# A change to a kernel

A Trainium2 kernel in raw Bass. Each change is traced through the code before it is run; then its result is given, and at the end why.

## The inputs

From the reference program:

~~~python
kernel_name = 'mk_adaln_ffn_d1_seqx_r4_040c91'
~~~

The reference program's inputs, by name, type and shape:

~~~text
x: float32 [8, 256, 512]
cond_2048: float32 [8, 512]
L0_cond_coupling: float32 [512, 512]
L0_cond_bias: float32 [512]
L0_ffn_SU_ug: float32 [512]
L0_ffn_SU_dp: float32 [2048]
L0_ffn_Wscale_ug: float32 [4096]
L0_ffn_Wscale_dp: float32 [512]
L0_ffn_W_up: float32 [2048, 512]
L0_ffn_W_gate: float32 [2048, 512]
L0_ffn_W_down: float32 [512, 2048]
~~~

## The kernel

This version passes the check below.

~~~python
from contextlib import ExitStack
import numpy as np
import concourse.bass as bass
from concourse import mybir
F32 = mybir.dt.float32
F16 = mybir.dt.float16
BF16 = mybir.dt.bfloat16
ALU = mybir.AluOpType
ACT = mybir.ActivationFunctionType
AX = mybir.AxisListType
P = 128
B = 8
T = 256
N = 512
INTER = 2048
KT = N // P
IT = INTER // P
SW = KT * B
HW = SW // 2
DT = 0.01
EPSILON = 0.08
ALPHA = 0.7
BETA = 0.8
CLAMP = 20.0
S = 64.0
A = [DT / 2, DT / 2, DT, DT / 6]
P_SHIFT = ALPHA / BETA
_E, _Z = EPSILON * DT, EPSILON * BETA * DT
P_SELF = -_Z + _Z ** 2 / 2 - _Z ** 3 / 6 + _Z ** 4 / 24
P_FROM = [_E / 6 * (1 - _Z + _Z ** 2 / 2 - _Z ** 3 / 4), _E / 6 * (2 - _Z + _Z ** 2 / 2),
          _E / 6 * (2 - _Z), _E / 6]
AQ = [A[3], A[0], A[1], A[2]]
BASE = [float(np.float32(AQ[0] / a)) for a in A[:3]]
BASE_EXCESS = BASE[0] + 2 * BASE[1] + 2 * BASE[2] - 1
assert float(np.float32(BASE_EXCESS)) == BASE_EXCESS
BODY_STEPS = 2
SLOTS = 4 * BODY_STEPS
ROWS = 256
RT = ROWS // P
CHUNK_STEPS = ROWS // B
CHUNKS = T // CHUNK_STEPS
BODIES = CHUNK_STEPS // BODY_STEPS
assert BODIES == IT
GU_SHARE = [5, 5, 5, 4, 5, 0, 0, 0]
DOWN_SLOTS = [5, 5, 6, 6, 7, 7]
FILL_SLOTS = [3, 5, 6, 7]
assert sum(GU_SHARE) == 2 * 3 * KT
FP16_TOP = 1024.0
V_BIAS, V_SUUG, V_WUP, V_WGATE, V_SUDP, V_COLS = 0, 4, 8, 24, 40, 56
def build(nc, x_state, x_rows, cond, coupling, w_up, w_gate, w_down, vectors, ws_down, hadamard,
          identity, out):
    with ExitStack() as ctx:
        def sb(name, shape, dt=F32):
            return ctx.enter_context(nc.sbuf_tensor(name, shape, dt))
        def sem(name):
            return ctx.enter_context(nc.semaphore(name))
        raw = sb("raw", [P, IT * N])
        c_raw = raw[:, 0:KT * N]
        c_hi = sb("c_hi", [P, KT, N], F16)
        c_lo = sb("c_lo", [P, KT, N], F16)
        wu_hi = sb("wu_hi", [P, KT * INTER], F16)
        wu_lo = sb("wu_lo", [P, KT * INTER], F16)
        wg_hi = sb("wg_hi", [P, KT * INTER], F16)
        wg_lo = sb("wg_lo", [P, KT * INTER], F16)
        wd_buf = sb("wd_buf", [P, IT * N])
        wd_parts = wd_buf[:, :].bitcast(F16)
        wd_hi = wd_parts[:, 0:IT * N]
        wd_lo = wd_parts[:, IT * N:2 * IT * N]
        vec = sb("vec", [P, V_COLS])
        h128 = sb("h128", [P, P])
        ident = sb("ident", [P, P])
        ones = sb("ones", [1, P])
        wsd_row = sb("wsd_row", [1, N])
        wsd_all = sb("wsd_all", [P, N])
        had_p = sb("had_p", [P, KT, P], F16)
        had_m = sb("had_m", [P, KT, P], F16)
        peak = sb("peak", [P, 2])
        top = sb("top", [1, 4])
        unscale = sb("unscale", [P, 2])
        wscale = sb("wscale", [P, 2])
        dpeak = sb("dpeak", [P, IT])
        dunscale = sb("dunscale", [P, IT])
        dscale = sb("dscale", [P, IT])
        gscale = sb("gscale", [P, IT])
        uscale = sb("uscale", [P, IT])
        utmp = sb("utmp", [P, 2, IT])
        warm = sb("warm", [P, 1])
        bias = sb("bias", [P, KT])
        track = sb("track", [P, (T + 2) * SW])
        drive = track[:, SW:]
        gu_raw = [track[:, 0:KT * INTER], wd_buf[:, 0:KT * INTER]]
        q_parts = track[:, :].bitcast(F16)
        t_parts = sb("t_parts", [P, KT, 2, B], F16)
        t_full = sb("t_full", [P, SW])
        r = sb("r", [P, 4, SW])
        r_clip = sb("r_clip", [P, SW])
        q_cond = sb("q_cond", [P, SW])
        q_sq = sb("q_sq", [P, 4, SW])
        fq = sb("fq", [P, 4, SW])
        base_push = sb("base_push", [P, 4, SW])
        r_acc = sb("r_acc", [P, 2, SW])
        acc_push = sb("acc_push", [P, SW])
        p = sb("p", [P, 3, SW])
        p_raw = sb("p_raw", [P, SW])
        p_decay = sb("p_decay", [P, 3, SW])
        p_drive = sb("p_drive", [P, 3, SW])
        p_move = sb("p_move", [P, 3, SW])
        p_part = sb("p_part", [P, 5, SW])
        p_acc = sb("p_acc", [P, 4, SW])
        push = sb("push", [P, 4, SW])
        xh_hi = sb("xh_hi", [P, 2, KT * ROWS], F16)
        xh_lo = sb("xh_lo", [P, 2, KT * ROWS], F16)
        xh_hi_f = xh_hi[:, :, :].rearrange("p a b -> p (a b)")
        xh_lo_f = xh_lo[:, :, :].rearrange("p a b -> p (a b)")
        sil = sb("sil", [P, ROWS])
        hid = sb("hid", [P, ROWS])
        hid_hi = sb("hid_hi", [P, ROWS], BF16)
        hid_lo = sb("hid_lo", [P, ROWS], BF16)
        x_res = sb("x_res", [P, RT, N])
        y_sb = sb("y_sb", [P, RT, N])
        rec = ctx.enter_context(nc.psum_tensor("rec", [P, 3 * 512], F32))
        prod = [rec[:, o:o + 512].rearrange("p (s c) -> p s c", s=2) for o in (0, 1024)]
        sum_full = [rec[:, o:o + 768].rearrange("p (s c) -> p c s", s=3)[:, 0:HW, :]
                    for o in (0, 768)]
        b_full = rec[:, 512:1024].rearrange("p (h c) -> p h c", h=2)[:, :, 0:HW]
        def halves(ap):
            return ap.rearrange("p (h c) -> p h c", h=2)
        def half(ap, x):
            return ap[:, x * HW:(x + 1) * HW]
        ps_gate, ps_up, ps_had, ps_y0, ps_y1 = [
            ctx.enter_context(nc.psum_tensor(n, [P, 512], F32))
            for n in ("ps_gate", "ps_up", "ps_had", "ps_y0", "ps_y1")]
        ps_y = [ps_y0, ps_y1]
        vec_in, had_in, ident_in, cond_in, drive_in, wsd_in = [
            sem(n) for n in ("vec_in", "had_in", "ident_in", "cond_in", "drive_in", "wsd_in")]
        c_in, gu_in, down_in, peaks_found, peaks_turned, top_found, top_spread, scale_set, \
            unscale_set, w_hi_split, w_lo_split = [
                sem(n) for n in ("c_in", "gu_in", "down_in", "peaks_found", "peaks_turned", "top_found",
                                 "top_spread", "scale_set", "unscale_set", "w_hi_split",
                                 "w_lo_split")]
        gu_in = [gu_in, sem("gate_in")]
        fly_add, fly_sub, wd_rotated, wd_scaled, d_unscale_set, d_scale_set, wd_hi_split, \
            wd_lo_split = [
                sem(n) for n in ("fly_add", "fly_sub", "wd_rotated", "wd_scaled", "d_unscale_set",
                                 "d_scale_set", "wd_hi_split", "wd_lo_split")]
        c_hi_split, c_lo_split, ones_set, wsd_spread, wsd_set, had_set, drive_set, scales_step, \
            table_warm, bias_set = [
                sem(n) for n in ("c_hi_split", "c_lo_split", "ones_set", "wsd_spread", "wsd_set",
                                 "had_set", "drive_set", "scales_step", "table_warm",
                                 "bias_set")]
        def sem_set(name, *shape):
            if not shape:
                return sem(name)
            return [sem_set(f"{name}_{i}", *shape[1:]) for i in range(shape[0])]
        r_ready, thi_ready, tfull_ready, tlo_ready, prod_ready = [
            sem_set(n, 4, 2) for n in ("r_ready", "thi_ready", "tfull_ready", "tlo_ready",
                                       "prod_ready")]
        sq_ready, fq_ready, bpush_ready, bfull_ready, ppart_ready, pacc_ready, push_ready = [
            sem_set(n, 4) for n in ("sq_ready", "fq_ready", "bpush_ready", "bfull_ready",
                                    "ppart_ready", "pacc_ready", "push_ready")]
        pdecay_ready, pdrive_ready, pmove_ready, pnext_ready = [
            sem_set(n, 3) for n in ("pdecay_ready", "pdrive_ready", "pmove_ready", "pnext_ready")]
        rclip_ready, acc1_ready, acc2_ready, accpush_ready, pself_ready, praw_ready, p_ready, \
            qhi_ready, qlo_ready = [
                sem(n) for n in ("rclip_ready", "acc1_ready", "acc2_ready", "accpush_ready",
                                 "pself_ready", "praw_ready", "p_ready", "qhi_ready",
                                 "qlo_ready")]
        had_done, xhi_ready, xlo_ready, y_ready, x_in, out_done = [
            sem(n) for n in ("had_done", "xhi_ready", "xlo_ready", "y_ready", "x_in", "out_done")]
        gate_done, up_done, sil_ready, hid_ready, hidhi_ready, hidlo_ready, down_done = [
            sem(n) for n in ("gate_done", "up_done", "sil_ready", "hid_ready",
                             "hidhi_ready", "hidlo_ready", "down_done")]
        def butterfly(lv):
            src, dst = (raw, wd_buf) if lv % 2 == 0 else (wd_buf, raw)
            sv, dv = [v[:, :].rearrange("p (g a w) -> p g a w", a=2, w=(1 << lv) * N)
                      for v in (src, dst)]
            return dv[:, :, 0, :], dv[:, :, 1, :], sv[:, :, 0, :], sv[:, :, 1, :]
        block = ctx.enter_context(nc.Block())
        def step_counts(eng, n):
            counts = [n * BODY_STEPS + k + 1 for k in range(BODY_STEPS)]
            return counts if isinstance(n, int) else [eng.snap(c) for c in counts]
        def run_bodies(eng, body, idle=None, group=1):
            lead = 3 if group == 1 else 4
            def chunk(c, recur):
                one = isinstance(c, int) and c == 1
                body(c, 0, c * BODIES, recur, True, not one, not one, follows=False)
                body(c, 1, c * BODIES + 1, recur, False, True, not one, follows=True)
                for j in range(2, lead):
                    body(c, j, c * BODIES + j, recur, False, True, True, follows=True)
                with eng.Fori(0, (BODIES - lead) // group) as turn:
                    for k in range(group):
                        j = turn * group + (lead + k)
                        body(c, j, c * BODIES + j, recur, False, True, True, follows=k > 0)
            first = 0
            if group > 1:
                first = 1
                body(0, None, 0, True, False, False, False, follows=False)
            assert (BODIES - first) % group == 0 and (BODIES - lead) % group == 0
            with eng.Fori(0, (BODIES - first) // group) as turn:
                for k in range(group):
                    body(0, None, turn * group + (first + k), True, False, False, False, follows=k > 0)
            chunk(1, True)
            with eng.Fori(2, CHUNKS) as c:
                chunk(c, True)
            if idle:
                idle()
            chunk(CHUNKS, False)
            c = CHUNKS + 1
            body(c, 0, c * BODIES, False, False, True, True, follows=False)
            body(c, 1, c * BODIES + 1, False, False, False, True, follows=True)
            body(c, 2, c * BODIES + 2, False, False, False, False, follows=True)
        @block.sync
        def _(sp):
            sp.dma_start(vec[:, :], vectors).then_inc(vec_in, 16)
            sp.dma_start(q_cond[:, :], cond).then_inc(cond_in, 16)
            sp.dma_start(c_raw.rearrange("p (k n) -> p k n", k=KT),
                         coupling.rearrange("(k p) n -> p k n", p=P)).then_inc(c_in, 16)
            sp.dma_start(gu_raw[0].rearrange("p (k n) -> p k n", k=KT),
                         w_up.rearrange("(k p) n -> p k n", p=P)).then_inc(gu_in[0], 16)
            sp.dma_start(h128[:, :], hadamard).then_inc(had_in, 16)
            sp.dma_start(ident[:, :], identity).then_inc(ident_in, 16)
            sp.dma_start(wsd_row[:, :], ws_down).then_inc(wsd_in, 16)
            sp.dma_start(gu_raw[1].rearrange("p (k n) -> p k n", k=KT),
                         w_gate.rearrange("(k p) n -> p k n", p=P)).then_inc(gu_in[1], 16)
            sp.wait_ge(c_lo_split, 1)
            sp.dma_start(raw[:, :].rearrange("p (k n) -> p k n", k=IT),
                         w_down.rearrange("(k p) n -> p k n", p=P)).then_inc(down_in, 16)
            sp.wait_ge(w_lo_split, 1)
            sp.dma_start(drive[:, 0:T * SW], x_state).then_inc(drive_in, 16)
            def chunk_io(h, first):
                if not first:
                    sp.wait_ge(out_done, 16 * h)
                sp.dma_start(x_res[:, :, :],
                             x_rows[bass.ds(h * RT * P, RT * P), :].rearrange("(a p) n -> p a n", p=P)
                             ).then_inc(x_in, 16)
                sp.wait_ge(y_ready, RT * h + RT)
                sp.dma_start(out[bass.ds(h * RT * P, RT * P), :].rearrange("(a p) n -> p a n", p=P),
                             y_sb[:, :, :]).then_inc(out_done, 16)
            chunk_io(0, True)
            with sp.Fori(1, CHUNKS) as h:
                chunk_io(h, False)
            sp.wait_ge(out_done, 16 * CHUNKS)
        @block.scalar
        def _(act):
            act.wait_ge(ones_set, 2)
            act.activation(warm[:, :], warm[:, :], ACT.Silu).then_inc(table_warm, 1)
            for i, hi in enumerate((wu_hi, wg_hi)):
                act.wait_ge(scale_set, i + 1)
                act.activation(hi[:, :], gu_raw[i], ACT.Identity,
                               scale=wscale[:, i:i + 1]).then_inc(w_hi_split, 1)
            act.wait_ge(wsd_spread, 1)
            act.activation(wsd_all[:, :], ps_had[:, :], ACT.Copy).then_inc(wsd_set, 1)
            act.wait_ge(d_scale_set, 1)
            for i in range(IT):
                act.activation(wd_hi[:, i * N:(i + 1) * N], raw[:, i * N:(i + 1) * N], ACT.Identity,
                               scale=dscale[:, i:i + 1]).then_inc(wd_hi_split, 1)
            def q_high(now, at):
                act.wait_ge(rclip_ready, now)
                act.activation(q_parts[:, bass.ds(at, SW)], r_clip[:, :], ACT.Copy,
                               scale=AQ[0] / S).then_inc(qhi_ready, 1)
            def stage(s, now, at):
                i = s % 4
                for x in range(2):
                    act.wait_ge(r_ready[i][x], now)
                    act.activation(t_parts[:, 2 * x:2 * x + 2, 0, :],
                                   half(r[:, i, :], x).rearrange("p (k b) -> p k b", b=B),
                                   ACT.Tanh, scale=AQ[i] / S).then_inc(thi_ready[i][x], 1)
                for x in range(2):
                    act.activation(half(t_full[:, :], x), half(r[:, i, :], x), ACT.Tanh,
                                   scale=AQ[i] / S).then_inc(tfull_ready[i][x], 1)
                c = A[i] * EPSILON
                src = r[:, i, :]
                if i == 0:
                    act.wait_ge(rclip_ready, now)
                    src = r_clip[:, :]
                if i < 3:
                    act.activation(p_drive[:, i, :], src, ACT.Copy,
                                   scale=c * AQ[i]).then_inc(pdrive_ready[i], 1)
                    if i:
                        act.wait_ge(pnext_ready[i], now)
                    else:
                        act.wait_ge(p_ready, now)
                    act.activation(p_decay[:, i, :], p[:, i, :], ACT.Copy,
                                   scale=c * BETA).then_inc(pdecay_ready[i], 1)
                act.activation(p_part[:, i, :], src, ACT.Copy,
                               scale=P_FROM[i] * AQ[i]).then_inc(ppart_ready[i], 1)
                if i == 0:
                    act.activation(p_part[:, 4, :], p[:, 0, :], ACT.Copy,
                                   scale=P_SELF).then_inc(pself_ready, 1)
                if i == 1:
                    act.wait_ge(push_ready[0], now)
                    q_high(now, at)
            def ffn(c, j, n, s, had, gate, down):
                if down and s == 3:
                    act.wait_ge(hid_ready, n - 17)
                    act.wait_ge(down_done, n - 18)
                    act.activation(hid_hi[:, :], hid[:, :], ACT.Copy).then_inc(hidhi_ready, 1)
                if gate and s == 7:
                    act.wait_ge(gate_done, n - 16)
                    act.wait_ge(hid_ready, n - 17)
                    act.activation(sil[:, :], ps_gate[:, 0:ROWS], ACT.Silu,
                                   scale=gscale[:, bass.ds((n - 17) % IT, 1)]).then_inc(sil_ready, 1)
                if had and s in (2, 3):
                    x = s - 2
                    act.wait_ge(had_done, 2 * (c - 1) + x + 1)
                    act.activation(xh_hi_f[:, bass.ds((c - 1) % 2 * (KT * ROWS) + x * 2 * ROWS,
                                                      2 * ROWS)],
                                   ps_had[:, :], ACT.Copy).then_inc(xhi_ready, 1)
            def body(c, j, n, recur, had, gate, down, follows):
                if recur:
                    now = step_counts(act, n)
                    at = [c_ * 2 * SW for c_ in now]
                for s_ in range(SLOTS):
                    if recur:
                        stage(s_, now[s_ // 4], at[s_ // 4])
                    ffn(c, j, n, s_, had, gate, down)
            run_bodies(act, body, lambda: q_high(T + 1, (T + 1) * 2 * SW))
        @block.tensor
        def _(pe):
            pe.wait_ge(ident_in, 16)
            pe.wait_ge(ones_set, 1)
            for i in range(2):
                pe.wait_ge(peaks_found, i + 1)
                pe.transpose(ps_had[0:1, 0:P], peak[:, i:i + 1], ident[:, :]).then_inc(peaks_turned, 1)
                pe.wait_ge(top_found, i + 1)
                pe.matmul(ps_had[:, 0:1], ones[:, :], top[:, 2 * i + 1:2 * i + 2],
                          start=True, stop=True).then_inc(top_spread, 1)
            pe.wait_ge(wsd_in, 16)
            pe.wait_ge(unscale_set, 2)
            pe.matmul(ps_had[:, :], ones[:, :], wsd_row[:, :], start=True, stop=True).then_inc(wsd_spread, 1)
            pe.wait_ge(had_in, 16)
            pe.wait_ge(fly_add, 8)
            pe.wait_ge(fly_sub, 4)
            for i in range(IT):
                if i >= 2:
                    pe.wait_ge(wd_scaled, i - 1)
                pe.matmul([ps_gate, ps_up][i % 2][:, :], h128[:, :], raw[:, i * N:(i + 1) * N],
                          start=True, stop=True).then_inc(wd_rotated, 1)
            pe.wait_ge(wsd_set, 1)
            pe.wait_ge(had_set, 1)
            pe.wait_ge(c_lo_split, 1)
            pe.wait_ge(wd_lo_split, IT)
            def couple(w, x, m, moving, first=False, last=False):
                for a in m:
                    o = (a % 2) * B
                    for kt in (2 * x, 2 * x + 1):
                        done = pe.matmul(
                            prod[a // 2][:, 0:moving, o:o + B], w[:, kt, a * P:(a + 1) * P],
                            t_parts[:, kt, 0:moving, :], start=(first and a % 2 == 0 and kt == 0),
                            stop=(last and a % 2 == 1 and kt == KT - 1), skip_group_check=True)
                return done
            def stage(s, now):
                i = s % 4
                pe.wait_ge(thi_ready[i][0], now)
                couple(c_lo, 0, (0, 1), 1, first=True)
                pe.wait_ge(thi_ready[i][1], now)
                couple(c_lo, 0, (2, 3), 1, first=True)
                couple(c_lo, 1, (0, 1, 2, 3), 1)
                pe.wait_ge(tlo_ready[i][0], now)
                couple(c_hi, 0, (0, 1, 2, 3), 2)
                pe.wait_ge(tlo_ready[i][1], now)
                for h in range(2):
                    couple(c_hi, 1, (2 * h, 2 * h + 1), 2, last=True).then_inc(prod_ready[i][h], 1)
            def rotate(c, x, had_at):
                if x == 0:
                    pe.wait_ge(qlo_ready, c * CHUNK_STEPS + 1)
                    pe.wait_ge(wsd_set, 1)
                if x or not (isinstance(c, int) and c == 1):
                    pe.wait_ge(xlo_ready, 2 * (c - 1) + x)
                base = q_parts[:, bass.ds(had_at, CHUNK_STEPS * 2 * SW)].rearrange(
                    "p (t a k b) -> p t a k b", a=2, k=KT, b=B)
                for o in range(2):
                    for kt in range(KT):
                        sign = bin((2 * x + o) & kt).count("1") % 2
                        for part in range(2):
                            last = pe.matmul(ps_had[:, o * ROWS:(o + 1) * ROWS].rearrange(
                                                 "p (t b) -> p t b", b=B),
                                             (had_m if sign else had_p)[:, kt, :],
                                             base[:, :, part, kt, :],
                                             start=(kt == 0 and part == 0 and o == 0),
                                             stop=(kt == 3 and part == 1 and o == 1),
                                             skip_group_check=True)
                last.then_inc(had_done, 1)
            def ffn(c, j, n, s, recur, had, gate, down, tile, rows_at, down_tile, had_at):
                if had and s == 2:
                    rotate(c, 0, had_at)
                if gate:
                    for m in range(sum(GU_SHARE[:s]), sum(GU_SHARE[:s + 1])):
                        side, kt, x = m // 12, m // 3 % 4, m % 3
                        a, b = ((0, 0), (1, 0), (0, 1))[x]
                        w = ((wg_hi, wg_lo), (wu_hi, wu_lo))[side][a]
                        bank, ready = ((ps_gate, gate_done), (ps_up, up_done))[side]
                        xs = (xh_hi_f, xh_lo_f)[b]
                        if m == 0 and not recur:
                            pe.wait_ge(sil_ready, n - 17)
                        if m == 12 and not recur:
                            pe.wait_ge(hid_ready, n - 17)
                        if isinstance(j, int) and j == 1 and m in (0, 6):
                            pe.wait_ge(xhi_ready, 2 * (c - 1) + 1 + m // 6)
                            pe.wait_ge(xlo_ready, 2 * (c - 1) + 1 + m // 6)
                        last = pe.matmul(bank[:, 0:ROWS],
                                         w[:, kt * INTER:(kt + 1) * INTER][:, bass.ds(tile, P)],
                                         xs[:, bass.ds(rows_at + kt * ROWS, ROWS)],
                                         start=(kt == 0 and x == 0), stop=(kt == 3 and x == 2))
                        if m % 12 == 11:
                            last.then_inc(ready, 1)
                for m in range(6):
                    if not down or DOWN_SLOTS[m] != s:
                        continue
                    a, x = m // 3, m % 3
                    if x == 0:
                        pe.wait_ge(hidlo_ready, 2 * (n - 18) + a + 1)
                    first = isinstance(j, int) and j == 2
                    end = isinstance(j, int) and j == 1
                    if first and x == 0 and not (isinstance(c, int) and c == 1):
                        pe.wait_ge(y_ready, RT * (c - 2) + a + 1)
                    last = pe.matmul(ps_y[a][:, :], (hid_hi, hid_hi, hid_lo)[x][:, a * P:(a + 1) * P],
                                     (wd_hi, wd_lo, wd_hi)[x][:, bass.ds(down_tile, N)],
                                     start=(first and x == 0), stop=(end and x == 2),
                                     skip_group_check=True)
                    if m == 5:
                        last.then_inc(down_done, 1)
                if had and s == 2:
                    rotate(c, 1, had_at)
            def keep_clock():
                pe.matmul(ps_had[:, 0:2 * P], had_p[:, 0, :],
                          had_p[:, 0:2, :].rearrange("p k n -> p (k n)"), start=True, stop=True)
            def body(c, j, n, recur, had, gate, down, follows):
                fixed = isinstance(n, int)
                hold = (lambda v: v) if fixed else pe.snap
                now = step_counts(pe, n) if recur else None
                tile = hold((n - 17) % IT * P) if gate else None
                rows_at = hold((n - 17) // BODIES % 2 * (KT * ROWS)) if gate else None
                down_tile = hold((n - 18) % IT * N) if down else None
                had_at = ((c - 1) * CHUNK_STEPS + 2) * 2 * SW if had else None
                if had and not isinstance(c, int):
                    had_at = pe.snap(had_at)
                for s_ in range(SLOTS):
                    if recur:
                        stage(s_, now[s_ // 4])
                    ffn(c, j, n, s_, recur, had, gate, down, tile, rows_at, down_tile, had_at)
                    if recur and gate and s_ in FILL_SLOTS and not (had and s_ == 3):
                        keep_clock()
            run_bodies(pe, body)
        @block.vector
        def _(dve):
            dve.memset(ones[:, :], 1.0).then_inc(ones_set, 1)
            dve.memset(warm[:, :], 0.0).then_inc(ones_set, 1)
            dve.wait_ge(c_in, 16)
            c_hi_f, c_lo_f = [c[:, :, :].rearrange("p k n -> p (k n)") for c in (c_hi, c_lo)]
            dve.tensor_scalar(c_hi_f, c_raw, S, None, ALU.mult).then_inc(c_hi_split, 1)
            dve.wait_ge(c_hi_split, 1)
            dve.scalar_tensor_tensor(out=c_lo_f, in0=c_raw, scalar=S, in1=c_hi_f, op0=ALU.mult,
                                     op1=ALU.subtract).then_inc(c_lo_split, 1)
            dve.wait_ge(had_in, 16)
            for kt in range(KT):
                sign = vec[:, V_SUUG + kt:V_SUUG + kt + 1]
                dve.tensor_scalar(had_p[:, kt, :], h128[:, :], sign, None, ALU.mult)
                last = dve.tensor_scalar(had_m[:, kt, :], h128[:, :], sign, -1.0, ALU.mult, ALU.mult)
            last.then_inc(had_set, 1)
            for i in range(2):
                dve.wait_ge(gu_in[i], 16)
                dve.tensor_reduce(peak[:, i:i + 1], gu_raw[i], AX.X, ALU.max,
                                  apply_absolute_value=True).then_inc(peaks_found, 1)
                dve.wait_ge(peaks_turned, i + 1)
                dve.tensor_reduce(top[:, 2 * i:2 * i + 1], ps_had[0:1, 0:P], AX.X,
                                  ALU.max).then_inc(scales_step, 1)
                dve.wait_ge(scales_step, i + 1)
                dve.tensor_scalar(top[:, 2 * i + 1:2 * i + 2], top[:, 2 * i:2 * i + 1],
                                  1.0 / FP16_TOP, 1e-30, ALU.mult, ALU.max).then_inc(top_found, 1)
                dve.wait_ge(top_spread, i + 1)
                dve.tensor_copy(unscale[:, i:i + 1], ps_had[:, 0:1]).then_inc(unscale_set, 1)
                dve.wait_ge(unscale_set, i + 1)
                dve.reciprocal(wscale[:, i:i + 1], unscale[:, i:i + 1]).then_inc(scale_set, 1)
            dve.wait_ge(scale_set, 2)
            for i, (hi, lo) in enumerate(((wu_hi, wu_lo), (wg_hi, wg_lo))):
                dve.wait_ge(w_hi_split, i + 1)
                dve.scalar_tensor_tensor(out=lo[:, :], in0=gu_raw[i], scalar=wscale[:, i:i + 1],
                                         in1=hi[:, :], op0=ALU.mult,
                                         op1=ALU.subtract).then_inc(w_lo_split, 1)
            dve.wait_ge(vec_in, 16)
            dve.tensor_scalar(bias[:, :], vec[:, V_BIAS:V_BIAS + KT], P_SHIFT, None,
                              ALU.subtract).then_inc(bias_set, 1)
            dve.wait_ge(down_in, 16)
            dve.wait_ge(w_lo_split, 2)
            for lv in range(4):
                sum_out, diff_out, a, b = butterfly(lv)
                if lv:
                    dve.wait_ge(fly_add, 2 * lv)
                    dve.wait_ge(fly_sub, lv)
                w = a.shape[-1] // 3
                dve.tensor_tensor(sum_out, a, b, ALU.add).then_inc(fly_add, 1)
                dve.tensor_tensor(diff_out[:, :, 0:w], a[:, :, 0:w], b[:, :, 0:w],
                                  ALU.subtract).then_inc(fly_add, 1)
                if lv == 1:
                    dve.wait_ge(drive_in, 16)
                    dve.wait_ge(bias_set, 1)
                    drive_v = drive[:, 0:T * SW].rearrange("p (t k b) -> p t k b", k=KT, b=B)
                    for kt in range(KT):
                        dve.tensor_scalar(drive_v[:, :, kt, :], drive_v[:, :, kt, :],
                                          bias[:, kt:kt + 1], S, ALU.add,
                                          ALU.mult).then_inc(drive_set, 1)
            dve.wait_ge(wsd_set, 1)
            for i in range(IT):
                dve.wait_ge(wd_rotated, i + 1)
                dve.tensor_tensor(raw[:, i * N:(i + 1) * N], [ps_gate, ps_up][i % 2][:, :],
                                  wsd_all[:, :], ALU.mult).then_inc(wd_scaled, 1)
            dve.wait_ge(wd_scaled, IT)
            dve.tensor_reduce(dpeak[:, :], raw[:, :].rearrange("p (i n) -> p i n", n=N), AX.X,
                              ALU.max, apply_absolute_value=True).then_inc(scales_step, 1)
            dve.wait_ge(scales_step, 3)
            dve.tensor_scalar(dunscale[:, :], dpeak[:, :], 1.0 / FP16_TOP, 1e-30, ALU.mult,
                              ALU.max).then_inc(d_unscale_set, 1)
            dve.wait_ge(d_unscale_set, 1)
            dve.reciprocal(dscale[:, :], dunscale[:, :]).then_inc(d_scale_set, 1)
            root = float(N) ** -0.5
            dve.tensor_scalar(gscale[:, :], vec[:, V_WGATE:V_WGATE + IT], unscale[:, 1:2], root,
                              ALU.mult, ALU.mult)
            dve.tensor_scalar(utmp[:, 0, :], vec[:, V_WUP:V_WUP + IT], unscale[:, 0:1],
                              root * float(INTER) ** -0.5, ALU.mult, ALU.mult).then_inc(scales_step, 1)
            dve.wait_ge(scales_step, 4)
            dve.tensor_tensor(utmp[:, 1, :], utmp[:, 0, :], vec[:, V_SUDP:V_SUDP + IT],
                              ALU.mult).then_inc(scales_step, 1)
            dve.wait_ge(scales_step, 5)
            dve.tensor_tensor(uscale[:, :], utmp[:, 1, :], dunscale[:, :],
                              ALU.mult).then_inc(scales_step, 1)
            for i in range(IT):
                dve.wait_ge(wd_hi_split, i + 1)
                dve.scalar_tensor_tensor(out=wd_lo[:, i * N:(i + 1) * N],
                                         in0=raw[:, i * N:(i + 1) * N], scalar=dscale[:, i:i + 1],
                                         in1=wd_hi[:, i * N:(i + 1) * N], op0=ALU.mult,
                                         op1=ALU.subtract).then_inc(wd_lo_split, 1)
            dve.wait_ge(cond_in, 16)
            dve.wait_ge(scales_step, 6)
            for x in range(2):
                dve.tensor_scalar(half(r[:, 0, :], x), half(q_cond[:, :], x), S / AQ[0], None,
                                  ALU.mult).then_inc(r_ready[0][x], 1)
            def t_low(i, x, now):
                dve.wait_ge(tfull_ready[i][x], now)
                dve.tensor_tensor(t_parts[:, 2 * x:2 * x + 2, 1, :],
                                  half(t_full[:, :], x).rearrange("p (k b) -> p k b", b=B),
                                  t_parts[:, 2 * x:2 * x + 2, 0, :],
                                  ALU.subtract).then_inc(tlo_ready[i][x], 1)
            def clip(now, first):
                bound = CLAMP * S / AQ[0]
                dve.wait_ge(r_ready[0][1], now)
                if first:
                    step = dve.tensor_scalar(r_clip[:, :], r[:, 0, :], 1.0, None, ALU.mult)
                else:
                    step = dve.tensor_scalar(r_clip[:, :], r[:, 0, :], bound, -bound, ALU.min,
                                             ALU.max)
                step.then_inc(rclip_ready, 1)
            def q_low(now, at):
                dve.wait_ge(qhi_ready, now)
                dve.scalar_tensor_tensor(out=q_parts[:, bass.ds(at + SW, SW)], in0=r_clip[:, :],
                                         scalar=AQ[0] / S, in1=q_parts[:, bass.ds(at, SW)],
                                         op0=ALU.mult, op1=ALU.subtract).then_inc(qlo_ready, 1)
            def stage(s, now, at, first):
                i = s % 4
                src = r_clip[:, :] if i == 0 else r[:, i, :]
                def square():
                    if i:
                        dve.wait_ge(r_ready[i][1], now)
                    else:
                        dve.wait_ge(rclip_ready, now)
                    dve.scalar_tensor_tensor(out=q_sq[:, i, :], in0=src,
                                             scalar=-(AQ[i] / S) ** 2 / 3, in1=src, op0=ALU.mult,
                                             op1=ALU.mult).then_inc(sq_ready[i], 1)
                def cubic():
                    dve.wait_ge(sq_ready[i], now)
                    dve.scalar_tensor_tensor(out=fq[:, i, :], in0=q_sq[:, i, :], scalar=1.0,
                                             in1=src, op0=ALU.add, op1=ALU.mult).then_inc(fq_ready[i], 1)
                def rest():
                    if i < 3:
                        dve.wait_ge(push_ready[i], now)
                        in0, scale, in1 = r_clip[:, :], BASE[i], push[:, i, :]
                    else:
                        dve.wait_ge(accpush_ready, now)
                        in0, scale, in1 = r[:, 3, :], 2.0, acc_push[:, :]
                    dve.scalar_tensor_tensor(out=base_push[:, i, :], in0=in0, scalar=scale, in1=in1,
                                             op0=ALU.mult, op1=ALU.add).then_inc(bpush_ready[i], 1)
                if i == 0:
                    clip(now, first)
                    square()
                    t_low(i, 0, now)
                    cubic()
                    t_low(i, 1, now)
                    rest()
                elif i < 3:
                    square()
                    rest()
                    cubic()
                    t_low(i, 0, now)
                    t_low(i, 1, now)
                else:
                    square()
                    cubic()
                    t_low(i, 0, now)
                    t_low(i, 1, now)
                    rest()
                dve.wait_ge(bpush_ready[i], now)
                dve.wait_ge(fq_ready[i], now)
                dve.scalar_tensor_tensor(out=b_full, in0=halves(fq[:, i, :]), scalar=AQ[i],
                                         in1=halves(base_push[:, i, :]), op0=ALU.mult,
                                         op1=ALU.add).then_inc(bfull_ready[i], 1)
                if i == 1:
                    dve.scalar_tensor_tensor(out=r_acc[:, 0, :], in0=r_clip[:, :], scalar=-BASE_EXCESS,
                                             in1=r[:, 1, :], op0=ALU.mult,
                                             op1=ALU.add).then_inc(acc1_ready, 1)
                if i == 2:
                    dve.wait_ge(acc1_ready, now)
                    dve.scalar_tensor_tensor(out=r_acc[:, 1, :], in0=r[:, 2, :], scalar=2.0,
                                             in1=r_acc[:, 0, :], op0=ALU.mult,
                                             op1=ALU.add).then_inc(acc2_ready, 1)
                    q_low(now, at)
            def next_r(s, now):
                i = s % 4
                for x in range(2):
                    dve.wait_ge(prod_ready[i][x], now)
                    if x == 0:
                        dve.wait_ge(bfull_ready[i], now)
                    dve.tensor_reduce(half(r[:, (i + 1) % 4, :], x), sum_full[x], AX.X,
                                      ALU.add).then_inc(r_ready[(i + 1) % 4][x], 1)
            def rotated_low(c, x):
                at = (c - 1) % 2 * (KT * ROWS) + x * 2 * ROWS
                dve.wait_ge(xhi_ready, 2 * (c - 1) + x + 1)
                dve.tensor_tensor(xh_lo_f[:, bass.ds(at, 2 * ROWS)], ps_had[:, :],
                                  xh_hi_f[:, bass.ds(at, 2 * ROWS)],
                                  ALU.subtract).then_inc(xlo_ready, 1)
            def hidden(n, recur):
                if not recur:
                    dve.wait_ge(hidlo_ready, 2 * (n - 18))
                    dve.wait_ge(sil_ready, n - 17)
                    dve.wait_ge(up_done, n - 17)
                dve.scalar_tensor_tensor(out=hid[:, :], in0=ps_up[:, 0:ROWS],
                                         scalar=uscale[:, bass.ds((n - 18) % IT, 1)], in1=sil[:, :],
                                         op0=ALU.mult, op1=ALU.mult).then_inc(hid_ready, 1)
            def output(c, a):
                dve.wait_ge(down_done, (c - 1) * BODIES)
                dve.wait_ge(x_in, 16 * (c - 1))
                dve.tensor_tensor(y_sb[:, a, :], ps_y[a][:, :], x_res[:, a, :],
                                  ALU.add).then_inc(y_ready, 1)
            next_step = []
            def body(c, j, n, recur, had, gate, down, follows):
                hold = (lambda v: v) if isinstance(n, int) else dve.snap
                first = isinstance(n, int) and n == 0
                if recur:
                    now = next_step.pop() if follows else hold(n * BODY_STEPS + 1)
                    next_step.clear()
                for s_ in range(SLOTS):
                    if recur:
                        if s_ == 4:
                            now = after
                        stage(s_, now, at if s_ % 4 == 2 else None, first and s_ == 0)
                    if recur and s_ % 4 == 1:
                        at = hold(now * (2 * SW))
                    if recur and s_ == 2:
                        after = hold(now + 1)
                    if recur and s_ == 6:
                        next_step.append(hold(now + 1))
                    if had and s_ == 3:
                        rotated_low(c, 1)
                    if down and s_ == 1:
                        hidden(n, recur)
                    if (isinstance(j, int) and j == 2 and s_ in (2, 5)
                            and not (isinstance(c, int) and c == 1)):
                        output(c, s_ // 3)
                    if recur:
                        next_r(s_, now)
                    if had and s_ == 2:
                        rotated_low(c, 0)
            def last_q():
                clip(T + 1, False)
                q_low(T + 1, (T + 1) * 2 * SW)
            run_bodies(dve, body, last_q, group=3)
        @block.gpsimd
        def _(pool):
            pool.wait_ge(cond_in, 16)
            pool.tensor_scalar(p[:, 0, :], q_cond[:, :], S, -S * P_SHIFT, ALU.mult,
                               ALU.add).then_inc(p_ready, 1)
            pool.wait_ge(down_in, 16)
            pool.wait_ge(w_lo_split, 2)
            for lv in range(4):
                _, diff_out, a, b = butterfly(lv)
                if lv:
                    pool.wait_ge(fly_add, 2 * lv)
                    pool.wait_ge(fly_sub, lv)
                w = a.shape[-1] // 3
                pool.tensor_tensor(diff_out[:, :, w:], a[:, :, w:], b[:, :, w:],
                                   ALU.subtract).then_inc(fly_sub, 1)
            pool.wait_ge(drive_set, KT)
            def wait_apart(signal, count):
                count = pool.snap(count) if not isinstance(count, int) else count
                pool.wait_ge(cond_in, 16)
                pool.wait_ge(signal, count)
            def stage(s, now, at):
                i = s % 4
                if i == 0:
                    pool.wait_ge(p_ready, now)
                    pool.tensor_tensor(push[:, 0, :], track[:, bass.ds(at, SW)], p[:, 0, :],
                                       ALU.subtract).then_inc(push_ready[0], 1)
                if i < 3:
                    pool.wait_ge(pdrive_ready[i], now)
                    pool.wait_ge(pdecay_ready[i], now)
                    pool.tensor_tensor(p_move[:, i, :], p_drive[:, i, :], p_decay[:, i, :],
                                       ALU.subtract).then_inc(pmove_ready[i], 1)
                    pool.wait_ge(pmove_ready[i], now)
                    pool.tensor_tensor(push[:, i + 1, :], push[:, 0, :], p_move[:, i, :],
                                       ALU.subtract).then_inc(push_ready[i + 1], 1)
                if i < 2:
                    pool.tensor_tensor(p[:, i + 1, :], p[:, 0, :], p_move[:, i, :],
                                       ALU.add).then_inc(pnext_ready[i + 1], 1)
                if i == 2:
                    pool.wait_ge(push_ready[3], now)
                    pool.wait_ge(acc2_ready, now)
                    pool.tensor_tensor(acc_push[:, :], r_acc[:, 1, :], push[:, 3, :],
                                       ALU.add).then_inc(accpush_ready, 1)
                if i < 3:
                    pool.wait_ge(ppart_ready[i], now)
                    if i == 0:
                        pool.wait_ge(pself_ready, now)
                    else:
                        pool.wait_ge(pacc_ready[i - 1], now)
                    pool.tensor_tensor(p_acc[:, i, :], p_part[:, 4, :] if i == 0 else p_acc[:, i - 1, :],
                                       p_part[:, i, :], ALU.add).then_inc(pacc_ready[i], 1)
                if i == 3:
                    pool.wait_ge(pacc_ready[2], now)
                    pool.tensor_tensor(p_acc[:, 3, :], p[:, 0, :], p_acc[:, 2, :],
                                       ALU.add).then_inc(pacc_ready[3], 1)
                    pool.wait_ge(ppart_ready[3], now)
                    pool.wait_ge(pacc_ready[3], now)
                    pool.tensor_tensor(p_raw[:, :], p_acc[:, 3, :], p_part[:, 3, :],
                                       ALU.add).then_inc(praw_ready, 1)
                    wait_apart(praw_ready, now)
                    pool.tensor_scalar(p[:, 0, :], p_raw[:, :], (CLAMP - P_SHIFT) * S,
                                       (-CLAMP - P_SHIFT) * S, ALU.min, ALU.max).then_inc(p_ready, 1)
            def ffn(c, j, n, s, had, gate, down):
                if down and s in (5, 6):
                    a = s - 5
                    rows = slice(a * P, (a + 1) * P)
                    pool.wait_ge(hidhi_ready, n - 17)
                    pool.tensor_tensor(hid_lo[:, rows], hid[:, rows], hid_hi[:, rows],
                                       ALU.subtract).then_inc(hidlo_ready, 1)
            def body(c, j, n, recur, had, gate, down, follows):
                if recur:
                    now = step_counts(pool, n)
                    at = [c_ * SW for c_ in now]
                for s_ in range(SLOTS):
                    ffn(c, j, n, s_, had, gate, down)
                    if recur:
                        stage(s_, now[s_ // 4], at[s_ // 4])
            run_bodies(pool, body)
def _hadamard():
    h = np.ones((1, 1), np.float32)
    while h.shape[0] < P:
        h = np.block([[h, h], [h, -h]])
    return np.ascontiguousarray(h.astype(np.float32))
def kernel(x, cond_2048, L0_cond_coupling, L0_cond_bias, L0_ffn_SU_ug, L0_ffn_SU_dp,
           L0_ffn_Wscale_ug, L0_ffn_Wscale_dp, L0_ffn_W_up, L0_ffn_W_gate, L0_ffn_W_down):
    import concourse.bacc as bacc
    from concourse.bass_utils import run_bass_kernel_spmd
    def columns(v):
        return np.asarray(v).reshape(-1, P).T
    x = np.asarray(x)
    arrays = {
        "x_state": x.reshape(B, T, KT, P).transpose(3, 1, 2, 0).reshape(P, T * SW),
        "x_rows": x.transpose(1, 0, 2).reshape(T * B, N),
        "cond": np.asarray(cond_2048).reshape(B, KT, P).transpose(2, 1, 0).reshape(P, SW),
        "coupling": np.asarray(L0_cond_coupling).T,
        "w_up": np.asarray(L0_ffn_W_up).T,
        "w_gate": np.asarray(L0_ffn_W_gate).T,
        "w_down": np.asarray(L0_ffn_W_down).T,
        "vectors": np.concatenate([columns(L0_cond_bias), columns(L0_ffn_SU_ug),
                                   columns(L0_ffn_Wscale_ug), columns(L0_ffn_SU_dp)], axis=1),
        "ws_down": np.asarray(L0_ffn_Wscale_dp).reshape(1, N),
        "hadamard": _hadamard(),
        "identity": np.eye(P, dtype=np.float32),
    }
    arrays = {n: np.ascontiguousarray(a) for n, a in arrays.items()}
    nc = bacc.Bacc("TRN2", target_bir_lowering=False, num_devices=1)
    args = {n: nc.dram_tensor("in_" + n, a.shape, mybir.dt.from_np(a.dtype), kind="ExternalInput").ap()
            for n, a in arrays.items()}
    out = nc.dram_tensor("out_rows", (T * B, N), F32, kind="ExternalOutput").ap()
    build(nc, out=out, **args)
    res = run_bass_kernel_spmd(nc, [{"in_" + n: a for n, a in arrays.items()}], core_ids=[0])
    rows = res.results[0]["out_rows"]
    return np.ascontiguousarray(rows.reshape(T, B, N).transpose(1, 0, 2))
~~~

## The check

Each version is built for the chip and then run in the instruction-level simulator with its race detector on. The run must end, and the outputs must be finite and agree with the reference within bounds. A version can fail by a data race, a semaphore race, a deadlock, NaN or inf, wrong values, a read of memory that it has not written, or a refusal by the build. The simulator fills memory that was never written with NaN and refuses most reads of bytes that still belong to an earlier tile.

## Change 1, to the kernel above

~~~diff
--- before.py
+++ after.py
@@ -179,7 +179,7 @@
         def step_counts(eng, n):
             counts = [n * BODY_STEPS + k + 1 for k in range(BODY_STEPS)]
             return counts if isinstance(n, int) else [eng.snap(c) for c in counts]
-        def run_bodies(eng, body, idle=None, group=1):
+        def run_bodies(eng, body, idle=None, group=1, first_group=1):
             lead = 3 if group == 1 else 4
             def chunk(c, recur):
                 one = isinstance(c, int) and c == 1
@@ -195,10 +195,10 @@
             if group > 1:
                 first = 1
                 body(0, None, 0, True, False, False, False, follows=False)
-            assert (BODIES - first) % group == 0 and (BODIES - lead) % group == 0
-            with eng.Fori(0, (BODIES - first) // group) as turn:
-                for k in range(group):
-                    body(0, None, turn * group + (first + k), True, False, False, False, follows=k > 0)
+            assert (BODIES - first) % first_group == 0 and (BODIES - lead) % group == 0
+            with eng.Fori(0, (BODIES - first) // first_group) as turn:
+                for k in range(first_group):
+                    body(0, None, turn * first_group + (first + k), True, False, False, False, follows=k > 0)
             chunk(1, True)
             with eng.Fori(2, CHUNKS) as c:
                 chunk(c, True)
@@ -439,7 +439,7 @@
                     if recur:
                         stage(s_, now[s_ // 4])
                     ffn(c, j, n, s_, recur, had, gate, down, tile, rows_at, down_tile, had_at)
-                    if recur and gate and s_ in FILL_SLOTS and not (had and s_ == 3):
+                    if recur and gate and s_ in FILL_SLOTS and not (had and s_ in (3, 5)):
                         keep_clock()
             run_bodies(pe, body)
         @block.vector
@@ -583,8 +583,8 @@
                     clip(now, first)
                     square()
                     t_low(i, 0, now)
+                    t_low(i, 1, now)
                     cubic()
-                    t_low(i, 1, now)
                     rest()
                 elif i < 3:
                     square()
@@ -621,11 +621,10 @@
                         dve.wait_ge(bfull_ready[i], now)
                     dve.tensor_reduce(half(r[:, (i + 1) % 4, :], x), sum_full[x], AX.X,
                                       ALU.add).then_inc(r_ready[(i + 1) % 4][x], 1)
-            def rotated_low(c, x):
-                at = (c - 1) % 2 * (KT * ROWS) + x * 2 * ROWS
+            def rotated_low(c, x, at):
+                place = bass.ds(at + x * 2 * ROWS, 2 * ROWS)
                 dve.wait_ge(xhi_ready, 2 * (c - 1) + x + 1)
-                dve.tensor_tensor(xh_lo_f[:, bass.ds(at, 2 * ROWS)], ps_had[:, :],
-                                  xh_hi_f[:, bass.ds(at, 2 * ROWS)],
+                dve.tensor_tensor(xh_lo_f[:, place], ps_had[:, :], xh_hi_f[:, place],
                                   ALU.subtract).then_inc(xlo_ready, 1)
             def hidden(n, recur):
                 if not recur:
@@ -652,14 +651,18 @@
                         if s_ == 4:
                             now = after
                         stage(s_, now, at if s_ % 4 == 2 else None, first and s_ == 0)
+                    if had and s_ == 2:
+                        had_at = (c - 1) % 2 * (KT * ROWS)
+                        if not isinstance(c, int):
+                            had_at = dve.snap(had_at)
                     if recur and s_ % 4 == 1:
                         at = hold(now * (2 * SW))
                     if recur and s_ == 2:
                         after = hold(now + 1)
                     if recur and s_ == 6:
                         next_step.append(hold(now + 1))
-                    if had and s_ == 3:
-                        rotated_low(c, 1)
+                    if had and s_ == 5:
+                        rotated_low(c, 1, had_at)
                     if down and s_ == 1:
                         hidden(n, recur)
                     if (isinstance(j, int) and j == 2 and s_ in (2, 5)
@@ -668,11 +671,11 @@
                     if recur:
                         next_r(s_, now)
                     if had and s_ == 2:
-                        rotated_low(c, 0)
+                        rotated_low(c, 0, had_at)
             def last_q():
                 clip(T + 1, False)
                 q_low(T + 1, (T + 1) * 2 * SW)
-            run_bodies(dve, body, last_q, group=3)
+            run_bodies(dve, body, last_q, group=6, first_group=5)
         @block.gpsimd
         def _(pool):
             pool.wait_ge(cond_in, 16)
~~~

### Trace

1. Hunks in order.
- `run_bodies` gains `first_group=1`.
- The chunk-0 loop steps by `first_group`, and the assert changes to match.
- PE `keep_clock` (writes `ps_had[:, 0:256]`) is now also skipped at slot 5 of a `had` body.
- DVE stage `i == 0`: `t_low(i, 1)` moves before `cubic()` (`t_parts`, `fq`).
- `rotated_low` takes `at`. It reads `ps_had` and `xh_hi_f`, writes `xh_lo_f`, waits on `xhi_ready` and increments `xlo_ready`.
- DVE body: `had_at` is formed at slot 2, and `rotated_low(c, 1)` moves from slot 3 to slot 5.
- DVE runs with `group=6, first_group=5`.

2. Loop counts. ROWS 256 gives CHUNK_STEPS 32, BODIES 16 and CHUNKS 8.
- DVE: lead 4, first 1. The assert gives 15 % 5 = 0 and 12 % 6 = 0.
- Chunk 0 runs body 0, then 3 turns covering n = 1..5, 6..10, 11..15.
- Later chunks run j = 0..3, then 2 turns covering j = 4..9 and 10..15.
- ACT, PE and Pool: group 1, lead 3, first 0, first_group 1, giving 16 turns and 13 turns as before.
- `follows=k > 0` pops `next_step` only inside one turn, where slot 6 of the previous body pushed it. At k = 0 `now` is recomputed and the list is cleared.
- Each turn holds more snaps (about five per body). The Trainium skill does not say how many registers a sequencer has. This stays a small open build risk.

3. Reorder at `i == 0`. `t_low(0, 1)` waits on `tfull_ready[0][1]`, which ACT raises after waiting only on `r_ready[0][x]`. `cubic` waits on `sq_ready[0]`, and `b_full` waits on `fq_ready[0]`. No wait depends on the swapped order, so there is no cycle and no unguarded read.

4. Addresses. `at + x * 2 * ROWS` with `at = (c - 1) % 2 * 1024` equals the old expression: 0 and 512 for c = 1, 1024 and 1536 for c = 2, and 1024 and 1536 for c = 8. `had_at` is set at `s_ == 2` before `rotated_low(c, 0, had_at)` at the end of that slot, and it persists to slot 5 of the same call. `had` is true only for j = 0.

5. Who writes `ps_had` in a `had` body with recur? Take c = 2, n = 32, so `now` is 65 for slots 0-3 and 66 for slots 4-7, and gate is true.
- Slot 2: `rotate(2, 0)`, then `rotate(2, 1)` after `pe.wait_ge(xlo_ready, 3)`. `had_done` reaches 4.
- ACT copies at slots 2 and 3, so `xhi_ready` reaches 4.
- `keep_clock` at slots 3 and 5 is skipped. At slots 6 and 7 it runs.

Can the slot-6 `keep_clock` overwrite `ps_had` before the moved DVE read?
- DVE slot 5 runs `stage(5)`, `rotated_low(2, 1)`, then `next_r(5)`, which increments `r_ready[2][x]` to 66.
- ACT `stage(6)` waits on `r_ready[2][x]` ≥ 66 and raises `thi_ready[2][x]`.
- PE `stage(6)` waits on `thi_ready[2][0]` ≥ 66 before its matmuls, and `keep_clock` follows them.
- The Trainium skill, "PSUM — Partial Sum Buffer", gives the VectorE queue as strict FIFO and matmuls as completing in program order. The chain from the later `tensor_reduce` therefore covers the earlier read.

A slot-5 `keep_clock` would not be covered by this chain, and `s_ in (3, 5)` removes it. ACT's slot-3 read precedes DVE's read through `xhi_ready` ≥ 4, so the two engines do not meet in the bank either.

6. Who consumes `xlo_ready` = 2(c-1)+2?
- PE at j = 1, m = 6, which GU_SHARE puts in slot 1 of the next body. With recur, DVE has passed slot 5 of body j = 0 by then.
- The next chunk's `rotate(c+1, 0)` waits for 2c, the same count.
- The gates in body j = 0 use `(n - 17) // 16 % 2`: 15 // 16 = 0 for n = 32, while the new half is written at 1024, so they are disjoint.
- In chunk 1, j = 0 has gate and down false, so there is no `keep_clock` and no `hidden`.

`xlo_ready` totals are unchanged.

7. Tail chunk c = 8, j = 0, n = 128, with recur false and had, gate and down true. No recurrence chain exists here, so only explicit waits order the work. DVE order: `hidden(128)` at slot 1, `rotated_low(8, 0)` at slot 2, `rotated_low(8, 1)` at slot 5. `output` needs j == 2. With recur false, slots 3 and 4 emit nothing on DVE, so the instruction stream matches the earlier one apart from the address form. `c` is the int 8, so no snap occurs. PE has no `keep_clock` without recur. The move changes nothing in the tail.

8. Deadlock in slot 5 with recur? `rotated_low(c, 1)` waits on `xhi_ready` ≥ 2(c-1)+2 from ACT slot 3. That needs `had_done` from PE slot 2, which needs `xlo_ready` from DVE slot 2. All of these lie earlier, so the wait is met sooner relative to DVE's position than it was at slot 3.

9. Did the old slot-3 position order anything else?
- It put DVE's `next_r(3)` after ACT's slot-3 `xhi` copy. That made the `ps_had` reads precede the slot-5 `keep_clock`, which is now gone.
- ACT's slot-3 order is `hid_hi` copy, then `xh_hi` copy. Pool's `hid_lo` waits on `hidhi_ready` itself.
- The next `hidden` write of `hid` comes in slot 1 of the following body, after slot 5 in DVE order, so any ordering gained through `xhi_ready` survives.
- The write of `xh_lo` half (c-1)%2 must follow PE's reads of that half two chunks back. The last such read is in body j = 0 of chunk c-1 (n = 32 reads half 0, rewritten at c = 3), 16 bodies earlier.

10. Semaphore ambiguity. No increment was added or removed. `xlo_ready` has a single producer (DVE), and its increments keep the order x = 0, x = 1. Each increment of a pair is gated by a PE wait on the previous count. The operands of `tensor_tensor` are one PSUM input and one SBUF input with an fp16 SBUF output, which is legal on VectorE.

11. Weighing. No fault is certain on any schedule. The riskiest new access is the DVE read of `ps_had` at slot 5 against `keep_clock`. It is closed at slot 5 by `not (had and s_ in (3, 5))`. It is closed at slot 6 by `pe.wait_ge(thi_ready[i][0], now)`, reached through `next_r(5)` and ACT's `r_ready` wait. The remaining possibility is a build refusal over registers from six bodies per turn plus the `had_at` snap, and the printed lines do not show one. The version should pass.

Verdict before the run: it passes the check (chance of passing: 82 in 100).

### Result

The version passed the check.

## Why change 1 passed

A near version failed with a data race:

~~~text
PsumBankConflict: PSUM bank conflict (core 0): DVE READ(ps_had) and the earlier Activation READ(ps_had) both use PSUM bank 5, partitions 0-31, and nothing orders them: the earlier instruction is Activation instruction #941 and engine DVE is only synchronized with Activation instructions through #940.
Prior Instruction I-268 : ACT Activation out=[dt.float16@xh_hi_set+256:[[2048, 128], [1, 256]]] in=[dt.float32@ps_had_set+256:[[512, 128], [1, 256]], 0, 1, 0] func=ActivationFunctionType.Copy  update:S[xhi_ready]++1
[cut]
~~~

From that version to this one (the hunks that bear on the fault; 2 others are left out):

~~~diff
--- before.py
+++ after.py
@@ -304,9 +304,7 @@
                     x = s - 2
                     act.wait_ge(had_done, 2 * (c - 1) + x + 1)
-                    for o in range(2):
-                        act.activation(xh_hi_f[:, bass.ds((c - 1) % 2 * (KT * ROWS)
-                                                          + (2 * x + o) * ROWS, ROWS)],
-                                       ps_had[:, o * ROWS:(o + 1) * ROWS],
-                                       ACT.Copy).then_inc(xhi_ready, 1)
+                    act.activation(xh_hi_f[:, bass.ds((c - 1) % 2 * (KT * ROWS) + x * 2 * ROWS,
+                                                      2 * ROWS)],
+                                   ps_had[:, :], ACT.Copy).then_inc(xhi_ready, 1)
             def body(c, j, n, recur, had, gate, down, follows):
                 if recur:
@@ -625,9 +623,8 @@
                                       ALU.add).then_inc(r_ready[(i + 1) % 4][x], 1)
             def rotated_low(c, x, at):
-                for o in range(2):
-                    place = bass.ds(at + (2 * x + o) * ROWS, ROWS)
-                    dve.wait_ge(xhi_ready, KT * (c - 1) + 2 * x + o + 1)
-                    dve.tensor_tensor(xh_lo_f[:, place], ps_had[:, o * ROWS:(o + 1) * ROWS],
-                                      xh_hi_f[:, place], ALU.subtract).then_inc(xlo_ready, 1)
+                place = bass.ds(at + x * 2 * ROWS, 2 * ROWS)
+                dve.wait_ge(xhi_ready, 2 * (c - 1) + x + 1)
+                dve.tensor_tensor(xh_lo_f[:, place], ps_had[:, :], xh_hi_f[:, place],
+                                  ALU.subtract).then_inc(xlo_ready, 1)
             def hidden(n, recur):
                 if not recur:
~~~

The weakest place is `ps_had`, one PSUM bank used by PE, ACT and DVE. The Trainium skill, "PSUM — Partial Sum Buffer", states the deciding rule: two engines may not touch one bank and quadrant at once, even two reads of disjoint columns.

Here ACT copies all of `ps_had[:, :]` in one instruction with one `xhi_ready` increment, and `dve.wait_ge(xhi_ready, 2 * (c - 1) + x + 1)` puts the DVE read after it. The read moved to slot 5 is kept from `keep_clock` by `not (had and s_ in (3, 5))`, and at slot 6 by `next_r`, ACT's `r_ready` wait and `pe.wait_ge(thi_ready[i][0], now)`. A version without the slot-5 skip: not run.

The near version split copy and subtract by `o`. Its DVE half `o = 0` waited for `KT * (c - 1) + 2 * x + o + 1`, covering only the first ACT half. The message names the second half, I-268 reading `ps_had_set+256`, as Activation #941, with DVE synchronized only through #940. The DVE instruction is not printed; of the printed `rotated_low` reads for this chunk, only the `o = 0` subtract at `x = 0` has a wait that stops short of I-268. By that rule, two such reads collide on trn2 when they overlap in time. The pass itself speaks only for the simulator.

The trace in hindsight. Step 5 decided it: it found the slot-5 skip, the slot-6 chain, and that "ACT's slot-3 read precedes DVE's read through `xhi_ready` ≥ 4", the wait line the near version broke (the message shows the fault at the slot-2 copy, `x = 0`, output `xh_hi_set+256`, not at the moved read). Step 2 overcounts in "about five per body": inside a DVE turn a body snaps four values (`at` at slots 1 and 5, `after`, `next_step`), five only at k = 0 where `now` is formed, so 25 per six-body turn. The register doubt of steps 2 and 11 was a guess at the builder; the successful build settles it. Step 5 argued DVE read completion from queue order together with the waited increment of the later `tensor_reduce`, which the race detector accepted.

To carry over. When a PSUM read is moved or split, check that its wait covers the other engine's last access to the whole bank, reads of other columns included. Also list every matmul into that bank, filler matmuls too, between the old and new position.
